# A change to a kernel

A Trainium2 kernel in raw Bass. Each change is traced through the code before it is run; then its result is given, and at the end why.

## The inputs

The reference program's inputs, by name, type and shape:

~~~text
x: float32 [8, 256, 512]
ctx_2048: float32 [8, 256, 512]
mask_Bx1x2048_bf1: bool [8, 1, 512]
L0_xattn_Wq: float32 [256, 256]
L0_xattn_bq: float32 [256]
L0_xattn_Wk: float32 [256, 256]
L0_xattn_bk: float32 [256]
L0_xattn_Wv: float32 [256, 256]
L0_xattn_bv: float32 [256]
L1_xattn_ln1_w: float32 [512]
L1_xattn_ln1_b: float32 [512]
L1_xattn_ln2_w: float32 [512]
L1_xattn_ln2_b: float32 [512]
L1_xattn_maa_x: float32 [512]
L1_xattn_maa_w1: float32 [512, 160]
L1_xattn_maa_w2: float32 [5, 32, 512]
L1_xattn_maa_stack: float32 [1, 5, 512]
L1_xattn_time_decay: float32 [512]
L1_xattn_td_w1: float32 [512, 64]
L1_xattn_td_w2: float32 [64, 512]
L1_xattn_u: float32 [32, 16, 1]
L1_xattn_Wr: float32 [512, 512]
L1_xattn_Wk: float32 [512, 512]
L1_xattn_Wv: float32 [512, 512]
L1_xattn_Wg: float32 [512, 512]
L1_xattn_Wo: float32 [512, 512]
L1_xattn_gn_w: float32 [512]
L1_xattn_gn_b: float32 [512]
L1_xattn_ffn_maa_k: float32 [512]
L1_xattn_ffn_maa_r: float32 [512]
L1_xattn_Wfk: float32 [512, 512]
L1_xattn_Wfr: float32 [512, 512]
L1_xattn_Wfv: float32 [512, 512]
L2_xattn_ln1_scale: float32 [512]
L2_xattn_ln1_offset: float32 [512]
L2_xattn_wq1: float32 [512, 2048]
L2_xattn_bq1: float32 [2048]
L2_xattn_wk1: float32 [512, 2048]
L2_xattn_bk1: float32 [2048]
L2_xattn_wv1: float32 [512, 2048]
L2_xattn_bv1: float32 [2048]
L2_xattn_wo1: float32 [2048, 512]
L2_xattn_bo1: float32 [512]
L2_xattn_bias_k1: float32 [1, 1, 16, 128]
L2_xattn_bias_v1: float32 [1, 1, 16, 128]
L2_xattn_ln2_scale: float32 [512]
L2_xattn_ln2_offset: float32 [512]
L2_xattn_wq2: float32 [512, 2048]
L2_xattn_bq2: float32 [2048]
L2_xattn_wk2: float32 [512, 2048]
L2_xattn_bk2: float32 [2048]
L2_xattn_wv2: float32 [512, 2048]
L2_xattn_bv2: float32 [2048]
L2_xattn_wo2: float32 [2048, 512]
L2_xattn_bo2: float32 [512]
L2_xattn_bias_k2: float32 [1, 1, 16, 128]
L2_xattn_bias_v2: float32 [1, 1, 16, 128]
L2_xattn_ln_mlp_scale: float32 [512]
L2_xattn_ln_mlp_offset: float32 [512]
L2_xattn_w_fc1: float32 [512, 2048]
L2_xattn_b_fc1: float32 [2048]
L2_xattn_w_fc2: float32 [2048, 512]
L2_xattn_b_fc2: float32 [512]
L3_xattn_theta_w: float32 [128, 256]
L3_xattn_theta_b: float32 [128]
L3_xattn_phi_w: float32 [128, 256]
L3_xattn_phi_b: float32 [128]
L3_xattn_g_w: float32 [128, 256]
L3_xattn_g_b: float32 [128]
L3_xattn_w_w: float32 [256, 128]
L3_xattn_w_b: float32 [256]
L3_xattn_bn_gamma: float32 [256]
L3_xattn_bn_beta: float32 [256]
L3_xattn_bn_mean: float32 [256]
L3_xattn_bn_var: float32 [256]
~~~

## The kernel

This version passes the check below. Parts that the changes do not touch are left out, as marked.

~~~python
import itertools
from contextlib import ExitStack
import concourse.bass as bass
from concourse import mybir
B, L, E = 8, 256, 512
P = 128
EC = E // P
LC = L // P
LN_EPS = 1e-5
H0, D0 = 16, L // 16
G0 = 4
HG = H0 // G0
# ... lines 13 to 27 left out
AX = mybir.AxisListType
AHEAD = 128
# ... lines 30 to 32 left out
def layer0(nc, x, xT, ctx, mask_row, mask_col, wqk, qkb, fixed_rows, wv, bv, ident_in, strips, x1T):
    with ExitStack() as stack:
        def sb(name, shape, dt=F32):
            return stack.enter_context(nc.sbuf_tensor("a_" + name, shape, dt))
        sems = []
        def sem(name):
            sems.append(nc.alloc_semaphore("a_" + name))
            return sems[-1]
# ... lines 41 to 43 left out
        PAIRS = HG // 2
        NT = PAIRS * EC
# ... lines 46 to 51 left out
        M8R = sb("m8r", [P, E], U8)
        MBRR = sb("mbrr", [P, E], F32R)
        M8C = sb("m8c", [P, EC], U8)
        MCOL = sb("mcol", [P, EC])
        X = sb("x", [P, LC, E])
        C = sb("ctx", [P, LC, E])
        XH = sb("xh", [P, LC, E], F32R)
        XL = sb("xl", [P, LC, E], F32R)
        CH = sb("ch", [P, LC, E], F32R)
        CL = sb("cl", [P, LC, E], F32R)
# ... lines 62 to 66 left out
        QH = sb("qh", [P, E], F32R)
        QL = sb("ql", [P, E], F32R)
        KH = sb("kh", [P, E], F32R)
        KL = sb("kl", [P, E], F32R)
        QP = sb("qp", [P, G0, PAIRS, E], F32R)
        KP = sb("kp", [P, G0, PAIRS, E], F32R)
# ... lines 73 to 76 left out
        EX = sb("ex", [P, 4, 2, E])
        OT = sb("ot", [P, PAIRS, E])
# ... lines 79 to 82 left out
        MSQ = sb("msq", [P, EC, HG, D0])
        ST = sb("st", [P, 2, L])
        NV = sb("nv", [P, 1])
        RN = sb("rn", [P, 1])
        SUMS = sb("sums", [P, 2, LC])
# ... lines 88 to 93 stand in the diff
        ps = stack.enter_context(nc.psum_tensor("a_ps", [P, 8, 512], F32))
        BT, BM, BO, BX = 0, 4, 6, 7
        fixed_in = dma_sem("fixed_in")
# ... lines 97 to 108 stand in the diff
        m_ps, m_read, nm_ready, nmT_ps, nmT_sb, max_in = [sem(n) for n in ("m_ps", "m_read", "nm_ready", "nmT_ps", "nmT_sb", "max_in")]
        t_ps, ex_ready, w_ps, ot_ready, tr_ps, u_ready, u_read = [sem(n) for n in ("t_ps", "ex_ready", "w_ps", "ot_ready", "tr_ps", "u_ready", "u_read")]
        std_ready = sem("std_ready")
        out_stored, last_stored, passed, out_ready = dma_sem("out_stored"), dma_sem("last_stored"), sem("passed"), sem("out_ready")
        N_IN, N_STATS, N_HEADS = 3 * 16, 2 * 16, HG * 16
# ... lines 114 to 120 stand in the diff
        def head_rows(a):
            return slice(ROWS * a, ROWS * a + ROWS)
        def scratch_rows(s, o, first, count):
            return strips[s, o, first:first + count, :, :].rearrange("r h e -> h r e")
        @block.sync
        def _(sp):
# ... lines 127 to 133 stand in the diff
                sp.dma_start(M8R[:, :], mask_row[b]).then_inc(inputs_in, 16)
            def load_statistics(b):
                sp.wait_ge(stats_read, b + AHEAD)
                sp.sem_inc(passed, 1)
                sp.dma_start(M8C[:, :], mask_col[b]).then_inc(stats_x_in, 16)
                sp.dma_start(XT[:, :, :], xT[b].rearrange("(k p) c -> p k c", p=P)).then_inc(stats_x_in, 16)
# ... lines 140 to 168 left out
            def place_strips(b, g):
                sp.wait_ge(scratch_in[g // 2], (b + 1) * N_SCRATCH + AHEAD)
                sp.sem_inc(passed, 1)
                sp.wait_ge(t_ps, (b * G0 + g - G0 + 1) * NT + AHEAD)
# ... lines 173 to 179 left out
            for dst, src in ((QKB[:, :, :], qkb), (WV, wv), (BVB[:, :], bv), (ID[:, :], ident_in)):
                sp.dma_start(dst, src).then_inc(consts_in, 16)
# ... lines 182 to 228 left out
        def _(pool):
# ... lines 230 to 233 left out
            def cut_x(b):
                pool.wait_ge(x_high, b + 1 + AHEAD)
                pool.sem_inc(passed, 1)
                pool.tensor_tensor(XL[:, :, :], X[:, :, :], XH[:, :, :], ALU.subtract).then_inc(x_low, 1)
            def cut_c(b):
                pool.wait_ge(c_high, b + 1 + AHEAD)
                pool.sem_inc(passed, 1)
                pool.tensor_tensor(CL[:, :, :], C[:, :, :], CH[:, :, :], ALU.subtract).then_inc(c_low, 1)
                pool.drain().then_inc(inputs_read, 1)
            def copy_values(b, g):
                heads = slice(g * HG, (g + 1) * HG)
                pool.wait_ge(vs_ready, b * 2 + 2 + AHEAD)
                pool.sem_inc(passed, 1)
                pool.wait_ge(w_ps, (b * G0 + g - G0 + 1) * NT + AHEAD)
                pool.sem_inc(passed, 1)
                pool.tensor_copy(VF[:, :, heads, 0:D0], VS[:, :, g * CG:(g + 1) * CG].rearrange("p c (h d) -> p c h d", h=HG)).then_inc(v_copied, 1)
            def group_moments(b, g):
# ... lines 251 to 259 left out
                pool.tensor_tensor(var, U[:, s, :, :, D0:], MSQ[:, :, :, :], ALU.subtract).then_inc(u_read, 1)
                pool.drain()
                pool.tensor_scalar(VAR[:, :, cols], VAR[:, :, cols], 0.0, None, ALU.max).then_inc(var_v, 1)
            def normalize(b):
                pool.wait_ge(st_read, b + 1 + AHEAD)
                pool.sem_inc(passed, 1)
                pool.wait_ge(stats_x_in, (b + 1) * N_STATS + AHEAD)
                pool.sem_inc(passed, 1)
                pool.tensor_tensor(XM[:, :, :], XT[:, :, :], ST[:, 0:1, :].broadcast_to([P, EC, L]), ALU.subtract)
                pool.drain().then_inc(stats_read, 1)
# ... lines 270 to 277 left out
                pool.tensor_tensor(XM[:, :, :], XM[:, :, :], MEAN[:, :, :], ALU.add)
                pool.drain()
            def mask_out(b):
                for c in range(EC):
                    pool.tensor_scalar(OUT[:, c, :], XM[:, c, :], MCOL[:, c:c + 1], None, ALU.mult)
# ... lines 283 to 291 stand in the diff
            def group_1(b, prior):
                if prior is not None:
                    shift(prior)
                    mask_out(prior)
                copy_values(b, 2)
                group_moments(b, 0)
                if prior is not None:
                    pool.wait_ge(out_stored, (prior + 1) * 16)
                    pool.sem_inc(passed, 1)
            def group_2(b):
                copy_values(b, 3)
                group_moments(b, 1)
            def group_3(b, more, further=True):
# ... lines 305 to 308 left out
                if more:
                    copy_values(b + 1, 0)
            cut_c(0)
            copy_values(0, 0)
# ... lines 313 to 337 left out
        def _(pe):
# ... lines 339 to 371 left out
            def statistics(b):
                pe.wait_ge(cols_ready, b + 1 + AHEAD)
                pe.wait_ge(u_ready, (b * G0 + 2) * PAIRS + 1 + AHEAD)
                for i, k in itertools.product(range(2), range(LC)):
                    mm = pe.transpose(ps[:, BX, i * L + k * P:i * L + (k + 1) * P], COLS[:, i, k:k + 1].broadcast_to([P, P]), ID[:, :])
                mm.then_inc(st_ps, 1)
            def maxima(b, g, m, bank=BM, waited=0):
# ... lines 379 to 382 left out
                pe.wait_ge(m_read, it * NT + m - waited + AHEAD)
# ... lines 384 to 391 left out
            def scores(b, g, n):
# ... lines 393 to 396 left out
                pe.wait_ge(ex_ready, it * NT + n - 1 + AHEAD)
# ... lines 398 to 402 left out
            def weighted(b, g, n):
                it = b * G0 + g
                p, k = divmod(n, EC)
                if n == 0:
                    pe.wait_ge(v_square, it + 1 + AHEAD)
                    pe.wait_ge(v_copied, it + 1 + AHEAD)
                if k == 0:
                    pe.wait_ge(ot_ready, it * PAIRS + p + AHEAD)
                pe.wait_ge(ex_ready, it * NT + n + 1 + AHEAD)
                for a in range(2):
                    mm = pe.matmul(ps[64 * a:64 * a + VCOLS, BO, :], VF[:, k, g * HG + 2 * p + a, :], EX[:, n % 4, a, :], start=(k == 0),
                                   stop=(k == EC - 1), skip_group_check=True)
                mm.then_inc(w_ps, 1)
# ... lines 416 to 420 left out
            def before(b, g):
                return (b, g - 1) if g > 0 else (b - 1, G0 - 1)
            def group(b, g, left=3, first=False, more=True):
                it = b * G0 + g
                projected = more and g % 2 == 0
                for n in range(NT):
# ... lines 427 to 436 stand in the diff
                        else:
                            pe.wait_ge(u_ready, it * PAIRS - 1 + AHEAD)
                        if g == 0:
                            pe.wait_ge(vs_ready, (b + 1) * 2 + AHEAD)
                        if g == G0 - 1:
                            pe.wait_ge(st_read, b + 1 + AHEAD)
                        turn_maxima(*after(b, g))
                    if n == OLD_PAIR_AT and not first:
# ... lines 445 to 448 left out
                        turn_pair(*before(b, g), 1)
                    if projected and n == QUERIES_AT:
                        if first:
                            pe.wait_ge(nmT_sb, it + 2 + AHEAD)
                        project_queries(b + 1, g // 2)
                    if projected and n == KEYS_AT:
# ... lines 455 to 458 left out
                    if n == PAIR_AT:
# ... lines 460 to 481 left out
            for m in range(NT):
# ... lines 483 to 485 left out
            for m in range(NT):
                maxima(0, 1, m, (BM, BT, BT + 2)[(NT + m) % 3], 2)
            pe.wait_ge(m_read, 2 * NT + AHEAD)
            group(0, 0, first=True)
# ... lines 490 to 493 left out
                group(b + 1, 0)
                group(b + 1, 1)
            group(B - 2, 2)
            group(B - 2, 3)
            group(B - 1, 0, more=False)
# ... lines 499 to 504 stand in the diff
        @block.scalar
        def _(act):
            for s, o in itertools.product(range(2), range(OCT)):
                act.dma_start(strips[s, o, ROW_MASK:, :, :].rearrange("r h e -> r (h e)"), fixed_rows[s]).then_inc(fixed_in, 16)
# ... lines 509 to 511 left out
            def queries(b, o, bank=BX):
                stage_free(b, o)
                act.wait_ge(q_ps, b * OCT + o + 1 + AHEAD)
                act.activation(QH[:, :], ps[:, bank, :], ACT.Identity, bias=QKB[:, 0, o:o + 1]).then_inc(qh_ready, 1)
            def keys(b, o, bank=BX):
                act.wait_ge(k_ps, b * OCT + o + 1 + AHEAD)
                act.activation(KH[:, :], ps[:, bank, :], ACT.Identity, bias=QKB[:, 1, o:o + 1]).then_inc(kh_ready, 1)
            def cut_x(b, k):
                if k == 0:
                    act.wait_ge(inputs_in, (b + 1) * N_IN + AHEAD)
                    act.wait_ge(q_ps, b * OCT + AHEAD)
                mm = act.activation(XH[:, k, :], X[:, k, :], ACT.Copy)
                if k == LC - 1:
                    mm.then_inc(x_high, 1)
            def cut_c(b, k):
                if k == 0:
                    act.wait_ge(inputs_in, (b + 1) * N_IN + AHEAD)
                    act.wait_ge(k_ps, b * OCT + AHEAD)
                    act.wait_ge(v_ps, b * 2 + AHEAD)
                mm = act.activation(CH[:, k, :], C[:, k, :], ACT.Copy)
                if k == LC - 1:
                    mm.then_inc(c_high, 1)
            def square_values(b, g):
                heads = slice(g * HG, (g + 1) * HG)
                act.wait_ge(vs_ready, b * 2 + 2 + AHEAD)
                act.wait_ge(w_ps, (b * G0 + g - G0 + 1) * NT + AHEAD)
                act.activation(VF[:, :, heads, D0:V2C], VS[:, :, g * CG:(g + 1) * CG].rearrange("p c (h d) -> p c h d", h=HG), ACT.Square).then_inc(v_square, 1)
            def take_pair(b, g, p):
# ... lines 540 to 542 left out
                act.activation(OT[:, p, :], ps[:, BO, :], ACT.Copy).then_inc(ot_ready, 1)
            def group(b, g, prior=None, first=False, more=True, further=True):
                it = b * G0 + g
                for n in range(NT):
                    act.wait_ge(t_ps, it * NT + n + 1 + AHEAD)
                    act.wait_ge(w_ps, it * NT + n - 3 + AHEAD)
# ... lines 549 to 575 stand in the diff
                    act.activation(VAR[:, :, :], VAR[:, :, :], ACT.Sqrt).then_inc(std_ready, 1)
            act.wait_ge(wqk_in, 16 + AHEAD)
            act.activation(WH[:, :, :, 1, :], WQK[:, :, :, 1, :], ACT.Copy).then_inc(wk_high, 1)
            for k in range(LC):
                cut_x(0, k)
            for k in range(LC):
                cut_c(0, k)
            act.wait_ge(weights_split, 2 + AHEAD)
            queries(0, 0, BT)
            keys(0, 0, BT + 1)
# ... lines 586 to 591 stand in the diff
            group(0, 1)
            with act.Fori(0, B - 2) as b:
                group(b, 2)
                group(b, 3)
                group(b + 1, 0, prior=b)
                group(b + 1, 1, prior=b)
            group(B - 2, 2)
            group(B - 2, 3, further=False)
            group(B - 1, 0, prior=B - 2, more=False)
            group(B - 1, 1, prior=B - 2, more=False)
            group(B - 1, 2, more=False)
            group(B - 1, 3, more=False, further=False)
            take_pair(B - 1, G0 - 1, 1)
            act.wait_ge(var_v, B * G0 - 1 + AHEAD)
            act.activation(VAR[:, :, 0:(G0 - 1) * CG], VAR[:, :, 0:(G0 - 1) * CG], ACT.Sqrt).then_inc(std_ready, 1)
            act.wait_ge(var_last, 1 + AHEAD)
            act.activation(VAR[:, :, (G0 - 1) * CG:], VAR[:, :, (G0 - 1) * CG:], ACT.Sqrt).then_inc(root_last, 1)
        @block.vector
        def _(dve):
            start_ahead(dve, sems[1::3])
            def mask_rows(b, half):
                cols = slice(half * L, (half + 1) * L)
                if half == 0:
                    dve.wait_ge(inputs_in, (b + 1) * N_IN + AHEAD)
                    dve.wait_ge(scratch_in[1], b * N_SCRATCH + AHEAD)
# ... lines 617 to 645 stand in the diff
            def take_rows(b):
                dve.wait_ge(st_ps, b + 1 + AHEAD)
                dve.tensor_copy(ST[:, :, :], ps[:, BX, :].rearrange("p (s t) -> p s t", s=2)).then_inc(st_read, 1)
            def copy_mask(b):
                dve.wait_ge(stats_x_in, (b + 1) * N_STATS + AHEAD)
# ... lines 651 to 657 left out
            dve.tensor_tensor(WL[:, :, :, 0, :], WQK[:, :, :, 0, :], WH[:, :, :, 0, :], ALU.subtract)
            dve.wait_ge(wk_high, 1 + AHEAD)
            dve.tensor_tensor(WL[:, :, :, 1, :], WQK[:, :, :, 1, :], WH[:, :, :, 1, :], ALU.subtract).then_inc(weights_split, 1)
            dve.wait_ge(x_high, 1 + AHEAD)
            dve.tensor_tensor(XL[:, :, :], X[:, :, :], XH[:, :, :], ALU.subtract).then_inc(x_low, 1)
            dve.wait_ge(consts_in, 4 * 16 + AHEAD)
            dve.tensor_scalar(QKB[:, 0, :], QKB[:, 0, :], float(D0) ** -0.5, None, ALU.mult)
            dve.drain().then_inc(weights_split, 1)
            def queries(b, o, bank=BX):
                dve.wait_ge(scratch_in[1 - o], (b + o) * N_SCRATCH + AHEAD)
                dve.wait_ge(qh_ready, b * OCT + o + 1 + AHEAD)
                dve.scalar_tensor_tensor(QL[:, :], ps[:, bank, :], QKB[:, 0, o:o + 1], QH[:, :], ALU.add, ALU.subtract).then_inc(ql_ready, 1)
            def keys(b, o, bank=BX):
                dve.wait_ge(kh_ready, b * OCT + o + 1 + AHEAD)
                dve.scalar_tensor_tensor(KL[:, :], ps[:, bank, :], QKB[:, 1, o:o + 1], KH[:, :], ALU.add, ALU.subtract).then_inc(kl_ready, 1)
            def take_max(b, g, m, bank=BM):
                it, s = b * G0 + g, g % 2
                p, c = divmod(m, EC)
                dve.wait_ge(m_ps, it * NT + m + 1 + AHEAD)
                dve.tensor_reduce(NM[:, s, :].rearrange("p (h c) -> p h c", h=HG)[:, 2 * p:2 * p + 2, c:c + 1], ps[:, bank:bank + 2, :], AX.X, ALU.max, negate=True)\
                   .then_inc(m_read, 1)
                if m == NT - 1:
# ... lines 680 to 685 left out
            def take_moments(b, g, p):
# ... lines 687 to 689 left out
                dve.reciprocal(DEN[:, p, :, :, :], tile[:, :, :, V2C:V2C + 1])
# ... lines 691 to 701 left out
            def group(b, g, left=3, prior=None, first=False, more=True, further=True):
                for n in range(NT):
# ... lines 704 to 707 left out
                    if left and n == TURN_AT:
                        turned_maxima(*after(b, g))
                    if n == OLD_PAIR_AT and not first:
# ... lines 711 to 714 left out
                    if more and g % 2 == 0 and n == QUERIES_AT:
                        queries(b + 1, g // 2)
                    if more and g % 2 == 0 and n == KEYS_AT:
# ... lines 718 to 720 left out
                    if n == PAIR_AT:
# ... lines 722 to 724 left out
                    if first and n == 0:
                        mask_rows(1, 0)
                    if first and n == 2:
                        mask_rows(1, 1)
                    if g == G0 - 1 and further and n == 1:
# ... lines 730 to 746 stand in the diff
                split = "p c (h d) -> p c h d"
                dve.wait_ge(u_read, B * G0 - 1 + AHEAD)
                dve.drain()
                dve.tensor_tensor(MSQ[:, :, :, :], U[:, s, :, :, 0:D0], U[:, s, :, :, 0:D0], ALU.mult)
                dve.drain()
                dve.tensor_tensor(MSQ[:, :, :, :], U[:, s, :, :, D0:], MSQ[:, :, :, :], ALU.subtract)
                dve.drain()
                dve.tensor_scalar(VAR[:, :, cols].rearrange(split, h=HG), MSQ[:, :, :, :], 0.0, None, ALU.max).then_inc(var_last, 1)
                dve.wait_ge(parts_out, 1 + AHEAD)
                dve.wait_ge(root_last, 1 + AHEAD)
# ... lines 757 to 766 left out
            keys(0, 0, BT + 1)
            queries(0, 1, BT + 2)
            keys(0, 1, BT + 3)
            dve.tensor_copy(WVH[:, :, :], WV)
            dve.drain()
# ... lines 772 to 781 stand in the diff
                take_max(0, 0, m, (BM, BT, BT + 2)[m % 3])
            turned_maxima(0, 0)
            for m in range(NT):
                take_max(0, 1, m, (BM, BT, BT + 2)[(NT + m) % 3])
            group(0, 0, first=True)
            group(0, 1)
            with dve.Fori(0, B - 2) as b:
                group(b, 2)
                group(b, 3)
                group(b + 1, 0, prior=b)
                group(b + 1, 1, prior=b)
            group(B - 2, 2)
            group(B - 2, 3, further=False)
            group(B - 1, 0, prior=B - 2, more=False)
            group(B - 1, 1, left=2, prior=B - 2, more=False)
            group(B - 1, 2, left=1, more=False)
            group(B - 1, 3, left=0, more=False, further=False)
# ... lines 799 to 809 left out
def layer1(nc, x1T, prevs, s0, vecs, w8, maa_w1, maa_w2, td_w1, td_w2, selv, selg, blk, bmc, bb, x2T):
    with ExitStack() as stack:
        def sb(name, shape, dt=F32):
            return stack.enter_context(nc.sbuf_tensor("b_" + name, shape, dt))
        sems = []
        def sem(name):
            sems.append(nc.alloc_semaphore("b_" + name))
            return sems[-1]
# ... lines 818 to 827 left out
        W = sb("w", [P, 8, EC, E])
        W1 = sb("w1", [P, EC, 5 * DM])
        W2 = sb("w2", [P, 5, E])
# ... lines 831 to 838 left out
        VEC = sb("vec", [P, NV1, EC])
# ... lines 840 to 860 left out
        SB = sb("sb", [P, RING, 2, 2, L + 1])
# ... lines 862 to 866 left out
        RS = sb("rs", [P, L])
# ... lines 868 to 884 left out
        consts_in, w1_in, pv_in, memset_done, sel_ready, bo_ready = [sem(n) for n in ("consts_in", "w1_in", "pv_in", "memset_done", "sel_ready", "bo_ready")]
        weights_in = [dma_sem(f"weights_in{w}") for w in range(8)]
        x_in, s0_in, res_in = sem("x_in"), [sem(f"s0_in{i}") for i in range(2)], sem("res_in")
        a_mean, a_xc, a_sq, a_var, a_sd, a_rs, a_xn, a_xp, a_sx, a_z = [sem("a_" + n) for n in ("mean", "xc", "sq", "var", "sd", "rs", "xn", "xp", "sx", "z")]
        h_ps, t_ready, mix_ps, mix_read, xf_ready = [sem(n) for n in ("h_ps", "t_ready", "mix_ps", "mix_read", "xf_ready")]
        pa_ps, pa_read, v_read, rk_ready, w_ready, gt_ready = [sem(n) for n in ("pa_ps", "pa_read", "v_read", "rk_ready", "w_ready", "gt_ready")]
        spread_ps, first_in, a_ready, s_ready, y_ready, y_used, og_ready = [sem(n) for n in ("spread_ps", "first_in", "a_ready", "s_ready", "y_ready", "y_used", "og_ready")]
        gm_ps, gc_ready, gq_ready, gv_ps, gd_ready, gr_ready, bb_ps, gs_ready, gn_ready, gated = \
            [sem(n) for n in ("gm_ps", "gc_ready", "gq_ready", "gv_ps", "gd_ready", "gr_ready", "bb_ps", "gs_ready", "gn_ready", "gated")]
        wo_ps, x1_ready, p_mean, p_xc, p_sq, p_var, p_sd, p_rs, p_xn, p_xp, p_sx = \
            [sem(n) for n in ("wo_ps", "x1_ready", "p_mean", "p_xc", "p_sq", "p_var", "p_sd", "p_rs", "p_xn", "p_xp", "p_sx")]
        fk_in, fr_in, fk_ps, kk_ready, fr_ps, tr_ready, fv_ps, fv_read, out_ready, out_stored = \
            [sem(n) for n in ("fk_in", "fr_in", "fk_ps", "kk_ready", "fr_ps", "tr_ready", "fv_ps", "fv_read", "out_ready", "out_stored")]
# ... lines 898 to 919 left out
        def due_post(slot, first, last=B - 2):
# ... lines 921 to 925 left out
        def _(sp):
# ... lines 927 to 932 left out
            for dst, src in ((SELF, selv), (SELG[:, :, :], selg), (BO[:, 0, :], blk[0]), (BM[:, :], blk[1]), (BMC[:, :, :], bmc), (BB[:, :, :], bb)):
                sp.dma_start(dst, src).then_inc(consts_in, 16)
# ... lines 935 to 1215 left out
        def _(act):
            act.wait_ge(pv_in, 2 * 16 + AHEAD)
            act.wait_ge(memset_done, 1 + AHEAD)
            def pre_stage(slot):
                t = due(slot, ACT_AT["square"])
                if t is not None:
# ... lines 1222 to 1224 left out
                    act.activation(SQA[:, :, :], XCA[:, :, :], ACT.Square).then_inc(a_sq, 1)
                t = due(slot, ACT_AT["root"])
                if t is not None:
                    act.wait_ge(a_var, t + 1 + AHEAD)
                    act.activation(SDA[:, :], half(PF, 1), ACT.Sqrt, bias=EPS[:, 0:1]).then_inc(a_sd, 1)
# ... lines 1230 to 1244 left out
                for name, unit, dst in (("k", U_K, KT), ("r", U_R, RT)):
                    for i in range(2):
                        t = due(slot, ACT_AT[name][i])
                        if t is not None:
# ... lines 1249 to 1255 left out
                            act.activation(dst[:, third(t, i)], both(PA), ACT.Copy).then_inc(pa_read, 1)
# ... lines 1257 to 1260 left out
                for i in range(2):
                    t = due(slot, ACT_AT["tw2"][i])
                    if t is not None:
# ... lines 1264 to 1269 left out
                        act.activation(WT[:, third(t, i)], WT[:, third(t, i)], ACT.Exp, scale=-1.0).then_inc(w_ready, 1)
                for i in range(2):
                    t = due(slot, ACT_AT["bonus"][i])
                    if t is not None:
                        act.wait_ge(pa_ps, t * UNITS + U_BONUS + i + 1 + AHEAD)
                        act.activation(BON[:, 2 * i:2 * i + 2, :], both(PA), ACT.Copy).then_inc(pa_read, 1)
# ... lines 1276 to 1297 left out
            def post_stage(slot):
                s = due_post(slot, ACT_AT["gsquare"])
                if s is not None:
# ... lines 1301 to 1303 left out
                    act.activation(SQB[:, :, :], OG[:, s % 2], ACT.Square).then_inc(gq_ready, 1)
                s = due_post(slot, ACT_AT["groot"])
                if s is not None:
# ... lines 1307 to 1309 left out
                    act.activation(RS[0:NH1, :], half(PB, 0)[0:NH1, :], ACT.Sqrt, bias=EPS[0:NH1, 0:1]).then_inc(gd_ready, 1)
# ... lines 1311 to 1317 left out
                if s is not None:
                    act.wait_ge(p_xc, s + 1 + AHEAD)
                    act.wait_ge(gv_ps, s + 1 + AHEAD)
                    act.activation(SQB[:, :, :], OG[:, s % 2], ACT.Square).then_inc(p_sq, 1)
                s = due_post(slot, ACT_AT["root2"])
                if s is not None:
                    act.wait_ge(p_var, s + 1 + AHEAD)
                    act.activation(SDB[:, :], half(PB, 1), ACT.Sqrt, bias=EPS[:, 0:1]).then_inc(p_sd, 1)
# ... lines 1326 to 1334 left out
                for i in range(2):
                    s = due_post(slot, ACT_AT["fk"][i])
                    if s is not None:
# ... lines 1338 to 1342 left out
                        act.activation(KK[:, 2 * i:2 * i + 2, :], KK[:, 2 * i:2 * i + 2, :], ACT.Square).then_inc(kk_ready, 1)
                for i in range(2):
                    s = due_post(slot, ACT_AT["fr"][i], B - 2 - i)
                    if s is not None:
                        act.wait_ge(fr_ps, s * 2 + i + 1 + AHEAD)
                        act.activation(TR[:, 2 * i:2 * i + 2, :], both(PB), ACT.Tanh, scale=0.5).then_inc(tr_ready, 1)
            def states(b, q):
# ... lines 1350 to 1355 left out
                act.activation(SB[:, quad % RING, :, :, 0].rearrange("p s c -> p c s"),
                               S0[:, b % 2, 2 * i:2 * i + 2, 4 * jq + 2 * a:4 * jq + 2 * a + 2], ACT.Copy).then_inc(first_in, 1)
# ... lines 1358 to 1364 left out
            def last_stages():
# ... lines 1366 to 1368 left out
                act.activation(SQB[:, :, :], OG[:, s % 2], ACT.Square).then_inc(gq_ready, 1)
                act.activation(TR[:, 2:4, :], both(PB), ACT.Tanh, scale=0.5).then_inc(tr_ready, 1)
                act.wait_ge(gv_ps, s + 1 + AHEAD)
                act.wait_ge(bb_ps, s * 2 + AHEAD)
                act.activation(RS[0:NH1, :], half(PA, 0)[0:NH1, :], ACT.Sqrt, bias=EPS[0:NH1, 0:1]).then_inc(gd_ready, 1)
# ... lines 1374 to 1378 left out
                act.activation(SQB[:, :, :], OG[:, s % 2], ACT.Square).then_inc(p_sq, 1)
                act.wait_ge(p_var, s + 1 + AHEAD)
                act.activation(SDB[:, :], half(PF, 0), ACT.Sqrt, bias=EPS[:, 0:1]).then_inc(p_sd, 1)
# ... lines 1382 to 1388 left out
                for i in range(2):
# ... lines 1390 to 1392 left out
                    act.activation(KK[:, 2 * i:2 * i + 2, :], KK[:, 2 * i:2 * i + 2, :], ACT.Square).then_inc(kk_ready, 1)
                for i in range(2):
                    act.wait_ge(fr_ps, s * 2 + i + 1 + AHEAD)
                    act.activation(TR[:, 2 * i:2 * i + 2, :], both(LAST_GATES[i]), ACT.Tanh, scale=0.5).then_inc(tr_ready, 1)
            last_stages()
        @block.gpsimd
        def _(pool):
# ... lines 1400 to 1404 left out
            def pre_stage(slot):
# ... lines 1406 to 1410 left out
                if t is not None and t > 0:
                    pool.wait_ge(a_xp, t + 1 + AHEAD)
                    pool.wait_ge(mix_read, t * 10 + AHEAD)
                    pool.tensor_tensor(SXA[:, :, :], XPA[:, :, 0:L], XPA[:, :, 1:L + 1], ALU.subtract).then_inc(a_sx, 1)
# ... lines 1415 to 1432 left out
            def post_stage(slot):
# ... lines 1434 to 1445 left out
                if s is not None:
# ... lines 1447 to 1449 left out
                    pool.tensor_tensor(SXB[:, :, :], XPB[:, :, 0:L], XPB[:, :, 1:L + 1], ALU.subtract).then_inc(p_sx, 1)
# ... lines 1451 to 1464 left out
        def _(dve):
# ... lines 1466 to 1469 left out
            def constants():
                dve.wait_ge(consts_in, 6 * 16 + AHEAD)
# ... lines 1472 to 1503 left out
            def pre_stage(slot):
                t = due(slot, DVE_AT["mean"])
                if t is not None:
# ... lines 1507 to 1509 left out
                    dve.tensor_tensor(XCA[:, :, :], XA[:, :, :], half(PF, 0).unsqueeze(1).broadcast_to([P, EC, L]), ALU.subtract).then_inc(a_xc, 1)
                t = due(slot, DVE_AT["inverse"])
                if t is not None:
                    dve.wait_ge(a_sd, t + 1 + AHEAD)
                    dve.reciprocal(SDA[:, :], SDA[:, :]).then_inc(a_rs, 1)
# ... lines 1515 to 1519 left out
                if t is not None:
                    if t == 0:
                        dve.wait_ge(a_xp, 1 + AHEAD)
                        dve.tensor_tensor(SXA[:, :, :], XPA[:, :, 0:L], XPA[:, :, 1:L + 1], ALU.subtract).then_inc(a_sx, 1)
# ... lines 1524 to 1552 left out
            def post_stage(slot):
                for i in range(2):
                    s = due_post(slot, DVE_AT["gm"][i])
                    if s is not None:
                        dve.wait_ge(gm_ps, s * 2 + i + 1 + AHEAD)
                        dve.tensor_tensor(OG[:, s % 2, 2 * i:2 * i + 2, :], OG[:, s % 2, 2 * i:2 * i + 2, :],
                                          both(PB), ALU.subtract).then_inc(gc_ready, 1)
                s = due_post(slot, DVE_AT["ginverse"])
                if s is not None:
                    dve.wait_ge(gd_ready, s + 1 + AHEAD)
                    dve.reciprocal(RS[0:NH1, :], RS[0:NH1, :]).then_inc(gr_ready, 1)
# ... lines 1564 to 1578 left out
                if s is not None:
                    dve.wait_ge(p_mean, s + 1 + AHEAD)
                    dve.wait_ge(gated, s + 1 + AHEAD)
                    dve.tensor_tensor(OG[:, s % 2], XB[:, :, :], half(PB, 0).unsqueeze(1).broadcast_to([P, EC, L]), ALU.subtract).then_inc(p_xc, 1)
                s = due_post(slot, DVE_AT["inverse2"])
                if s is not None:
                    dve.wait_ge(p_sd, s + 1 + AHEAD)
                    dve.reciprocal(SDB[:, :], SDB[:, :]).then_inc(p_rs, 1)
# ... lines 1587 to 1623 left out
            def last_stages():
                r, s = B - 2, B - 1
                for i in range(2):
                    dve.wait_ge(gm_ps, s * 2 + i + 1 + AHEAD)
                    dve.tensor_tensor(OG[:, s % 2, 2 * i:2 * i + 2, :], OG[:, s % 2, 2 * i:2 * i + 2, :],
                                      both(LAST_BANKS[i]), ALU.subtract).then_inc(gc_ready, 1)
                dve.wait_ge(gd_ready, s + 1 + AHEAD)
                dve.reciprocal(RS[0:NH1, :], RS[0:NH1, :]).then_inc(gr_ready, 1)
# ... lines 1632 to 1654 left out
                dve.tensor_tensor(OG[:, s % 2], XL[:, :, :], half(PA, 0).unsqueeze(1).broadcast_to([P, EC, L]), ALU.subtract).then_inc(p_xc, 1)
                dve.wait_ge(p_sd, s + 1 + AHEAD)
                dve.wait_ge(p_sq, s + 1 + AHEAD)
                dve.reciprocal(SDB[:, :], SDB[:, :]).then_inc(p_rs, 1)
# ... lines 1659 to 1661 left out
                dve.tensor_tensor(SXB[:, :, :], XPB[:, :, 0:L], XPB[:, :, 1:L + 1], ALU.subtract).then_inc(p_sx, 1)
# ... lines 1663 to 1686 left out
def layer2(nc, x2T, ctxT, wq, wk, wv, heads, value_rows, part_mask, chunk_mask, downs, fc1, fc1_b, vec2, x3T, held):
    with ExitStack() as stack:
        def sb(name, shape, dt=F32):
            return stack.enter_context(nc.sbuf_tensor("c_" + name, shape, dt))
        sems = []
        def sem(name):
            sems.append(nc.alloc_semaphore("c_" + name))
            return sems[-1]
# ... lines 1695 to 1704 left out
        VEC = sb("vec", [P, 3, 3, EC])
# ... lines 1706 to 1721 left out
        RS = sb("rs", [P, 4])
# ... lines 1723 to 1743 left out
        S = {n: sem(n) for n in names.split()}
# ... lines 1745 to 1749 left out
        piece_in = [sem(f"piece_in{i}") for i in range(6)]
        piece_high = [sem(f"piece_high{i}") for i in range(6)]
        piece_cut = [sem(f"piece_cut{i}") for i in range(6)]
        rows_in = [sem(f"rows_in{i}") for i in range(2)]
# ... lines 1754 to 1900 left out
        def _(pool):
# ... lines 1902 to 1906 left out
            def cut(slot, count):
                pool.wait_ge(piece_high[slot], count + 1 + AHEAD)
                pool.sem_inc(passed, 1)
                pool.tensor_tensor(piece(WL, slot), piece(WR, slot), piece(WH, slot), ALU.subtract).then_inc(piece_cut[slot], 1)
# ... lines 1911 to 1920 left out
            def sum_squares(n):
                pool.wait_ge(sq_ready, (n + 1) * EC + AHEAD)
                pool.sem_inc(passed, 1)
                pool.tensor_tensor(SQ[:, 0, :], SQ[:, 0, :], SQ[:, 1, :], ALU.add)
                pool.tensor_tensor(SQ[:, 2, :], SQ[:, 2, :], SQ[:, 3, :], ALU.add)
                pool.drain()
                pool.tensor_tensor(SQ[:, 0, :], SQ[:, 0, :], SQ[:, 2, :], ALU.add).then_inc(sqs_ready, 1)
            def norm_low(n, ks):
                for k in ks:
                    pool.wait_ge(h_high, n * EC + k + 1 + AHEAD)
                    pool.sem_inc(passed, 1)
                    pool.tensor_tensor(HL[:, k, :], H[:, k, :], HH[:, k, :], ALU.subtract).then_inc(h_ready, 1)
# ... lines 1933 to 1978 left out
        def _(pe):
# ... lines 1980 to 2090 left out
            pe.wait_ge(consts_in, 6 * 16 + AHEAD)
# ... lines 2092 to 2199 left out
        def _(act):
            for dst, src in ((VEC[:, :, :, :], vec2), (HC[:, :, :], heads), (ID[:, :], held.ident_in), (FB[:, :, 0], fc1_b), (PMASK[:, :], part_mask),
                             (CMASK[:, :, :], chunk_mask)):
                act.dma_start(dst, src).then_inc(consts_in, 16)
# ... lines 2204 to 2215 left out
            def norm_full(n):
                for k in range(EC):
                    scale, bias = VEC[:, n % 3, V2_NW, k:k + 1], VEC[:, n % 3, V2_NB, k:k + 1]
# ... lines 2219 to 2282 left out
            for t in range(B):
# ... lines 2284 to 2293 left out
                def head(h4, c, at=None):
                    u, v = c % 2, c // 2
                    N = t * H2 + h4 * 4 + c
                    for i in range(4):
# ... lines 2298 to 2308 left out
                        act.activation(PR[:, i, 0:L + 1], ps[:, BS + 1 - i % 2, 0:L + 1], ACT.Exp, bias=NMS[:, i:i + 1], scale=float(K2) ** -0.5,
                                       accum_out=RS[:, i:i + 1])\
# ... lines 2311 to 2587 left out
        def sb(name, shape):
            return stack.enter_context(nc.sbuf_tensor("h_" + name, shape, F32))
# ... lines 2590 to 2603 left out
def layer3(nc, x3T, ctx, held, out):
    with ExitStack() as stack:
        def sb(name, shape, dt=F32):
            return stack.enter_context(nc.sbuf_tensor("d_" + name, shape, dt))
        def sem(name):
            return stack.enter_context(nc.semaphore("d_" + name))
        WT, WPG, BPG, WW, VEC, ID = held.wt, held.wpg, held.bpg, held.ww, held.vec, held.ident
        EPS = sb("eps", [P, 1])
        BN = sb("bn", [P, 2, 2])
        X = sb("x", [P, LC, E])
# ... lines 2614 to 2858 left out
~~~

## The check

Each version is built for the chip and then run in the instruction-level simulator with its race detector on. The run must end, and the outputs must be finite and agree with the reference within bounds. A version can fail by a data race, a semaphore race, a deadlock, NaN or inf, wrong values, a read of memory that it has not written, or a refusal by the build. The simulator fills memory that was never written with NaN and refuses most reads of bytes that still belong to an earlier tile.

## Change 1, to the kernel above

~~~diff
--- before.py
+++ after.py
@@ -88,6 +88,7 @@
         COLS = sb("cols", [P, 2, LC])
         MSQ_X = sb("msq_x", [P, LC])
         XS = sb("xs", [P, 2, E])
+        JUNK = sb("junk", [P, E])
         OUT = XQ
         WQK = EX[:, 0, :, :].rearrange("p a (b c d) -> p a b c d", b=LC, c=2)
         WV = XQ[:, 0:LC, :]
@@ -97,12 +98,13 @@
         scratch_in = [sem("scratch_in%d" % o) for o in range(OCT)]
         strips_in = [sem("strips_in%d" % g) for g in range(G0)]
         N_SCRATCH, N_STRIPS = 7 * 16, 4 * 16
-        consts_in, inputs_in, stats_x_in, memset_done, inputs_read, mask_read, stats_read = [sem(n) for n in ("consts_in", "inputs_in", "stats_x_in", "memset_done", "inputs_read", "mask_read", "stats_read")]
+        consts_in, inputs_in, stats_x_in, memset_done, inputs_read, stats_read = [sem(n) for n in ("consts_in", "inputs_in", "stats_x_in", "memset_done", "inputs_read", "stats_read")]
         x_high, x_low, c_high, c_low = [sem(n) for n in ("x_high", "x_low", "c_high", "c_low")]
         mask_ready, weights_split, cols_ready = sem("mask_ready"), sem("weights_split"), sem("cols_ready")
         wqk_in, wk_high, wv_split, parts_out = [sem(n) for n in ("wqk_in", "wk_high", "wv_split", "parts_out")]
-        x_summed, x_squared = sem("x_summed"), sem("x_squared")
-        var_x, root_x, var_v, var_last, root_last = [sem(n) for n in ("var_x", "root_x", "var_v", "var_last", "root_last")]
+        x_summed, x_squared, counted = sem("x_summed"), sem("x_squared"), sem("counted")
+        rn_ready = sem("rn_ready")
+        root_x, var_v, var_last, root_last = [sem(n) for n in ("root_x", "var_v", "var_last", "root_last")]
         q_ps, k_ps, qh_ready, kh_ready, ql_ready, kl_ready = [sem(n) for n in ("q_ps", "k_ps", "qh_ready", "kh_ready", "ql_ready", "kl_ready")]
         v_ps, vs_ready, pads_ready, v_square, v_copied = [sem(n) for n in ("v_ps", "vs_ready", "pads_ready", "v_square", "v_copied")]
         st_ps, st_read = sem("st_ps"), sem("st_read")
@@ -114,7 +116,7 @@
         stack.callback(nc.all_engine_barrier)
         stack.callback(lambda: nc.clear_and_free_semaphores(sems))
         block = stack.enter_context(nc.Block())
-        TURN_AT, OLD_PAIR_AT, QUERIES_AT, KEYS_AT, PAIR_AT = 1, 2, 3, 5, 6
+        TURN_AT, OLD_PAIR_AT, QUERIES_AT, KEYS_AT, PAIR_AT = 1, 2, 3, 4, 6
         VALUES_AT, STATS_AT = (5, 7), 7
         def after(b, g, by=1):
             return (b, g + by) if g + by < G0 else (b + 1, g + by - G0)
@@ -127,7 +129,9 @@
             def load_inputs(b):
                 sp.wait_ge(inputs_read, b + AHEAD)
                 sp.sem_inc(passed, 1)
-                sp.wait_ge(mask_read, b + AHEAD)
+                sp.wait_ge(x_summed, b * LC + AHEAD)
+                sp.sem_inc(passed, 1)
+                sp.wait_ge(counted, b + AHEAD)
                 sp.sem_inc(passed, 1)
                 sp.dma_start(X[:, :, :], x[b].rearrange("(k p) t -> p k t", p=P)).then_inc(inputs_in, 16)
                 sp.dma_start(C[:, :, :], ctx[b].rearrange("(k p) t -> p k t", p=P)).then_inc(inputs_in, 16)
@@ -283,9 +287,9 @@
                 pool.drain().then_inc(out_ready, 1)
                 pool.dma_start(x1T[b], OUT[:, :, :]).then_inc(out_stored, 16)
             def group_0(b, prior, more=True):
-                copy_values(b, 1)
                 if more:
                     cut_c(b + 1)
+                copy_values(b, 1)
                 if prior is not None:
                     group_moments(prior, G0 - 1)
                     spread_out(prior)
@@ -427,10 +431,10 @@
                     scores(b, g, n)
                     if left > 1:
                         maxima(*after(b, g, 2), n)
-                    if n > 0:
-                        weighted(b, g, n - 1)
+                    if n > 1:
+                        weighted(b, g, n - 2)
                     elif not first:
-                        weighted(*before(b, g), NT - 1)
+                        weighted(*before(b, g), NT - 2 + n)
                     if left and n == TURN_AT:
                         if first:
                             pe.wait_ge(nmT_sb, it + 1 + AHEAD)
@@ -499,6 +503,7 @@
             group(B - 1, 1, left=2, more=False)
             group(B - 1, 2, left=1, more=False)
             group(B - 1, 3, left=0, more=False)
+            weighted(B - 1, G0 - 1, NT - 2)
             weighted(B - 1, G0 - 1, NT - 1)
             pe.wait_ge(u_ready, B * G0 * PAIRS - 1 + AHEAD)
             turn_pair(B - 1, G0 - 1, 1)
@@ -549,27 +554,50 @@
                     act.activation(EX[:, n % 4, :, :], ps[:, BT + 2 * (n % 2):BT + 2 * (n % 2) + 2, :], ACT.Exp).then_inc(ex_ready, 1)
                     if g == 0 and n == 0 and not first:
                         square_values(b, 0)
-                    if n == 0 and not first:
+                    if g == 0 and more and n == 0:
+                        cut_c(b + 1, 0)
+                        cut_c(b + 1, 1)
+                    if n == 1 and not first:
                         if g > 0:
                             take_pair(b, g - 1, 1)
                         else:
                             take_pair(b - 1, G0 - 1, 1)
-                    if g == 0 and more and n in (1, 2):
-                        cut_c(b + 1, n - 1)
                     if n == 6 and g + 1 < G0:
                         square_values(b, g + 1)
-                    if g == 0 and n == QUERIES_AT:
-                        roots(b, prior)
+                    if g == 2 and more and n in (1, 2):
+                        square_inputs(b + 1, n - 1)
+                    if g == 1 and more and n == 4:
+                        count_valid(b + 1)
                     if more and g % 2 == 0 and n == QUERIES_AT:
                         queries(b + 1, g // 2)
-                    if n == 4:
+                    if n == 5:
                         take_pair(b, g, 0)
                     if more and g % 2 == 0 and n == KEYS_AT:
                         keys(b + 1, g // 2)
+                    if g == G0 - 1 and more and n == 3:
+                        column_moments(b + 1)
+                    if g == 0 and n == 5:
+                        roots(b, prior)
                     if g == G0 - 1 and n in (5, 6) and further:
                         cut_x(b + 2, n - 5)
+            def count_valid(b):
+                act.wait_ge(inputs_in, (b + 1) * N_IN + AHEAD)
+                act.activation(JUNK[:, :], M8R[:, :], ACT.Copy, accum_out=NV[:, :]).then_inc(counted, 1)
+            def column_moments(b):
+                act.wait_ge(rn_ready, b + 1 + AHEAD)
+                act.wait_ge(x_squared, (b + 1) * LC + AHEAD)
+                act.wait_ge(st_ps, b + AHEAD)
+                act.activation(COLS[:, :, :], SUMS[:, :, :], ACT.Copy, scale=RN[:, 0:1])
+                act.drain()
+                act.activation(MSQ_X[:, :], COLS[:, 0, :], ACT.Square)
+                act.drain()
+                for k in range(LC):
+                    act.activation(COLS[:, 1, k:k + 1], MSQ_X[:, k:k + 1], ACT.Relu, scale=-1.0, bias=COLS[:, 1, k:k + 1])
+                act.drain()
+            def square_inputs(b, k):
+                act.wait_ge(x_summed, b * LC + k + 1 + AHEAD)
+                act.activation(XS[:, k, :], XS[:, k, :], ACT.Square, accum_out=SUMS[:, 1, k:k + 1]).then_inc(x_squared, 1)
             def roots(b, prior):
-                act.wait_ge(var_x, b + 1 + AHEAD)
                 act.activation(COLS[:, 1, :], COLS[:, 1, :], ACT.Sqrt, bias=EPS[:, 0:1]).then_inc(root_x, 1)
                 if prior is not None:
                     act.wait_ge(var_v, (prior + 1) * G0 + AHEAD)
@@ -586,6 +614,10 @@
             queries(0, 1, BT + 2)
             keys(0, 1, BT + 3)
             square_values(0, 0)
+            count_valid(0)
+            for k in range(LC):
+                square_inputs(0, k)
+            column_moments(0)
             for k in range(LC):
                 cut_x(1, k)
             group(0, 0, first=True)
@@ -617,29 +649,13 @@
                 mm = dve.tensor_scalar(MBRR[:, cols], M8R[:, cols], -NEG, NEG, ALU.mult, ALU.add)
                 if half == 1:
                     mm.then_inc(mask_ready, 1)
-            def count_valid(b):
-                dve.tensor_reduce(NV[:, :], M8R[:, :], AX.X, ALU.add)
-                dve.drain().then_inc(mask_read, 1)
             def sum_inputs(b, k):
                 if k == 0:
                     dve.wait_ge(inputs_in, (b + 1) * N_IN + AHEAD)
                 dve.tensor_tensor_reduce(XS[:, k, :], X[:, k, :], M8R[:, :], 1.0, 0.0, ALU.mult, ALU.add, SUMS[:, 0, k:k + 1]).then_inc(x_summed, 1)
-            def sum_squares(b, k):
-                dve.wait_ge(x_summed, b * LC + k + 1 + AHEAD)
-                dve.tensor_tensor_reduce(XS[:, k, :], XS[:, k, :], XS[:, k, :], 1.0, 0.0, ALU.mult, ALU.add, SUMS[:, 1, k:k + 1]).then_inc(x_squared, 1)
-            def column_moments(b):
-                dve.wait_ge(x_squared, (b + 1) * LC + AHEAD)
-                dve.reciprocal(RN[:, :], NV[:, :])
-                dve.drain()
-                dve.tensor_scalar(COLS[:, :, :], SUMS[:, :, :], RN[:, 0:1], None, ALU.mult)
-                dve.drain()
-                dve.tensor_tensor(MSQ_X[:, :], COLS[:, 0, :], COLS[:, 0, :], ALU.mult)
-                dve.drain()
-                dve.tensor_tensor(MSQ_X[:, :], COLS[:, 1, :], MSQ_X[:, :], ALU.subtract)
-                dve.drain()
-                dve.tensor_scalar(MSQ_X[:, :], MSQ_X[:, :], 0.0, None, ALU.max)
-                dve.drain()
-                dve.tensor_copy(COLS[:, 1, :], MSQ_X[:, :]).then_inc(var_x, 1)
+            def count_inverse(b):
+                dve.wait_ge(counted, b + 1 + AHEAD)
+                dve.reciprocal(RN[:, :], NV[:, :]).then_inc(rn_ready, 1)
             def inverse_root(b):
                 dve.wait_ge(root_x, b + 1 + AHEAD)
                 dve.reciprocal(COLS[:, 1, :], COLS[:, 1, :]).then_inc(cols_ready, 1)
@@ -730,17 +746,15 @@
                         mask_rows(b + 2, 0)
                     if g == G0 - 1 and further and n == 3:
                         mask_rows(b + 2, 1)
-                    if g == 1 and more and n in (0, 4):
-                        sum_inputs(b + 1, n // 4)
-                    if g == 1 and more and n in (3, 5):
-                        sum_squares(b + 1, n // 4)
+                    if g == 1 and more and n == NT - 1:
+                        sum_inputs(b + 1, 0)
                     if g == 2 and more and n == 0:
-                        count_valid(b + 1)
+                        sum_inputs(b + 1, 1)
                     if g == 2 and n == 1:
                         copy_mask(b)
-                    if g == G0 - 1 and more and n == 4:
-                        column_moments(b + 1)
-                    if g == 0 and n == 6:
+                    if g == 2 and more and n == 1:
+                        count_inverse(b + 1)
+                    if g == 1 and n == 6:
                         inverse_root(b)
             def last_output():
                 s, cols = (B * G0 - 1) % 2, slice((G0 - 1) * CG, G0 * CG)
@@ -772,10 +786,7 @@
             dve.tensor_tensor(WVL[:, :, :], WV, WVH[:, :, :], ALU.subtract).then_inc(wv_split, 1)
             for k in range(LC):
                 sum_inputs(0, k)
-            for k in range(LC):
-                sum_squares(0, k)
-            count_valid(0)
-            column_moments(0)
+            count_inverse(0)
             take_values(0, 0, BO)
             take_values(0, 1)
             for m in range(NT):
~~~

### Trace

1. The diff, in order.
 - New SBUF tensor JUNK [P, E] F32.
 - Semaphores: mask_read and var_x go; counted and rn_ready come.
 - KEYS_AT moves from 5 to 4.
 - load_inputs waits on x_summed and counted instead of mask_read.
 - Pool group_0 calls cut_c before copy_values.
 - PE group lags `weighted` by two steps, with one more tail call.
 - ACT group moves cut_c, take_pair and roots, and adds square_inputs, count_valid and column_moments (NV, SUMS, COLS, MSQ_X, XS, JUNK).
 - ACT prologue gains the same three calls, after square_values(0, 0).
 - DVE loses count_valid, sum_squares and column_moments, and gains count_inverse (RN).
 - DVE group and DVE prologue are rescheduled.

2. JUNK adds 512 * 4 = 2048 bytes per partition. The full total cannot be formed from the printed lines, and the growth is small. JUNK is only written, by `act.activation(JUNK[:, :], M8R[:, :], ACT.Copy, accum_out=NV[:, :])`. Between two such writes column_moments drains ACT, so the write-after-write is ordered.

3. load_inputs(b) now needs x_summed >= 2b and counted >= b. For b=2 that means sum_inputs(1, 1), in DVE group (0,2) n=0, and count_valid(1), in ACT group (0,1) n=4. M8R has three readers: mask_rows, sum_inputs and count_valid. On DVE, mask_rows(1, ·) stands in group (0,0), before sum_inputs(1, ·), and the Trainium skill gives VectorE a strict FIFO queue. X is covered by x_summed, plus inputs_read from pool's drain after cut_c. The first consumer of load 2 is mask_rows(2, 0) in DVE group (0,3) n=1, later than all of these. No cycle here.

4. PE lag. For n=0, not first, `weighted(*before(b, g), NT - 2 + n)` gives index 6; n=1 gives 7; n=2 gives 0; n=7 gives 5. The tail adds 6 before 7. All eight indices run once per group, in order. EX has four slots and ACT's exp n waits w_ps >= it*NT+n-3, so slot n%4 is free once entry n-4 is consumed. PE reaches weighted n-4 at its step n-2, after scores(n-2), so exp n is not blocked by a later score.

5. take_pair(·, 1) needs index 7 of the previous group, which PE issues at its n=1; ACT takes it at n=1, after exp 1. weighted(7) waits ex_ready for the previous group's last exp only. Pair 0 ends at index 3, issued at PE n=5; ACT takes it at n=5. PE's index 4 at n=6 waits ot_ready for that pair, which ACT posts after exp 5. The steps interlock without a cycle.

6. SUMS, XS, RN and NV in the steady loop. Does sum_inputs(b+1, 0) in DVE group (b,1) n=7 overwrite SUMS while column_moments(b) reads it? DVE has run inverse_root(b) at n=6, waiting root_x >= b+1, which ACT posts after column_moments(b) and its drains. The same wait covers RN (rewritten at (b,2) n=1) and XS. NV is rewritten by count_valid(b+1) after ACT waited rn_ready >= b+1 in column_moments(b). COLS is guarded by `act.wait_ge(st_ps, b + AHEAD)`. All ordered.

7. column_moments itself. Scaling by RN[:, 0:1] is a per-partition pointer scale. MSQ_X is the square of the mean; Relu(-MSQ_X + COLS[:, 1]) equals the former max(difference, 0). The in-place bias column has the output's own [P, 1] shape. Drains separate the dependent ACT instructions, and roots then adds EPS under Sqrt. The arithmetic agrees.

8. The prologue, where ACT and DVE now depend on each other both ways. ACT's printed order after keys(0, 1, BT + 3) is:
 `square_values(0, 0)`
 `count_valid(0)`
 `square_inputs(0, k)` for k = 0, 1
 `column_moments(0)`.
 DVE's printed order after wv_split is:
 `sum_inputs(0, k)` for k = 0, 1
 `count_inverse(0)`
 `take_values(0, 0, BO)`
 `take_values(0, 1)`.

9. What does square_values(0, 0) wait for? `act.wait_ge(vs_ready, b * 2 + 2 + AHEAD)` with b=0 is 2 + 128 = 130, two increments above the starting 128. Its second wait, w_ps >= (0 - 4 + 1)*8 + 128 = 104, is met at the start.

10. Who posts vs_ready? The body of take_values is left out. The count of two per batch, also in PE's `vs_ready, (b + 1) * 2`, matches the two take_values calls for batch 0. VS is filled from the value projection in PSUM. The Trainium skill states that GpSimd and DMA cannot touch PSUM and that TensorE writes only to PSUM, so ACT or DVE must fill it. ACT's prologue before square_values(0, 0) holds casts, queries and keys, none of which makes VS. That leaves DVE's take_values.

11. What does count_inverse(0) wait for? `dve.wait_ge(counted, b + 1 + AHEAD)` is 129. The only printed increment of counted is the `.then_inc(counted, 1)` in ACT's count_valid. ACT's first count_valid is count_valid(0), which stands behind square_values(0, 0).

12. Running it: DVE finishes sum_inputs(0, 1), reaches count_inverse(0) with counted = 128 and stops. ACT finishes keys(0, 1), reaches square_values(0, 0) with vs_ready = 128 and stops at 130. DVE can post vs_ready only past count_inverse(0); ACT can post counted only past square_values(0, 0). Could another engine break this? No printed line of PE, pool or SP posts either one. In the old code count_valid(0) and column_moments(0) ran on DVE before take_values and needed nothing from ACT's later prologue, so the cycle is new.

13. Weighing. The steady-state accesses close through root_x, rn_ready, counted and x_summed. The prologue cycle between counted and vs_ready does not depend on timing: both instruction orders are fixed. It comes before the main groups and before any output, so no wrong output value can appear first, and the new accesses ahead of it are ordered. The residual doubt is the unprinted take_values body. The forecast is a hang in the prologue, ACT at vs_ready and DVE at counted.

Verdict before the run: it deadlocks (chance of passing: 4 in 100).

### Result

The version deadlocked.

~~~text
DeadlockException: Deadlock detected!
simulate(): machine quiescent with 26 timeline(s) still parked — deadlock:
  core 0 I-130: parked on SemWait { wait: SyncWait { sync_type: semaphore, id: 126, ant_name: Some("a_counted"), wait_mode: sem_ge_imm, wait_value: Some(129), wait_reg: None }, receive_overhead_ns: 0 }
  core 0 I-2438: parked on SemWait { wait: SyncWait { sync_type: semaphore, id: 139, ant_name: Some("a_vs_ready"), wait_mode: sem_ge_imm, wait_value: Some(130), wait_reg: None }, receive_overhead_ns: 4 }
  core 0 I-3241: parked on SemWait { wait: SyncWait { sync_type: semaphore, id: 126, ant_name: Some("a_counted"), wait_mode: sem_ge_imm, wait_value: Some(129), wait_reg: None }, receive_overhead_ns: 7 }
  core 0 I-518: parked on SemWait { wait: SyncWait { sync_type: semaphore, id: 139, ant_name: Some("a_vs_ready"), wait_mode: sem_ge_imm, wait_value: Some(130), wait_reg: None }, receive_overhead_ns: 8 }
  core 0 I-911: parked on SemWait { wait: SyncWait { sync_type: semaphore, id: 146, ant_name: Some("a_m_read"), wait_mode: sem_ge_imm, wait_value: Some(129), wait_reg: None }, receive_overhead_ns: 29 }
[cut]
~~~

## Trying a fix

Steps 8 to 12 already found this fault. In the message, `a_vs_ready` at 130 is the wait of `square_values(0, 0)`, and `a_counted` at 129 is the wait of `count_inverse(0)`; each poster stands behind the other's wait.

~~~diff
--- before.py
+++ after.py
@@ -614,9 +614,9 @@
             queries(0, 1, BT + 2)
             keys(0, 1, BT + 3)
-            square_values(0, 0)
             count_valid(0)
             for k in range(LC):
                 square_inputs(0, k)
             column_moments(0)
+            square_values(0, 0)
             for k in range(LC):
                 cut_x(1, k)
~~~

With `square_values(0, 0)` last, ACT posts counted and x_squared from loaded inputs and x_summed alone. DVE then passes `count_inverse(0)`, posts rn_ready and goes on to `take_values`, which likely posts vs_ready. No semaphore count or space changes, and v_square still precedes `group(0, 0)`. The remaining risk is a second fault that the early stop hid: a later wait among left-out lines, or the race detector's view of COLS, SUMS or M8R in the rescheduled groups. Chance of passing: 85 in 100.

The patched version passed the check.

The pass confirms that the moved `square_values(0, 0)` ends the circular wait; the patched version was not run on a chip. The patch cures the fault. The message shows each of the two waits twice; by the printed waits the other two fit `copy_values(0, 0)` on Pool and `load_inputs(1)` on SP, which are held up by the cycle and are no part of it. The squaring now also stands behind `column_moments(0)` and its waits. By the printed lines, moving `count_inverse(0)` behind `take_values(0, 1)` on DVE would break this cycle too; that was not run, and the body of `take_values` is left out. The rescheduled hunks passed together, and no run tested one alone.

## Why change 1 failed

The deciding rule rests on the Trainium skill, "Trainium Architecture — The Big Picture": each engine has its own instruction stream and meets the others only through semaphores. Its waits are met in stream order, so a post that stands behind a wait comes only after that wait is met. In the old kernel DVE counted for itself with its own `count_valid(0)`, so its prologue needed no later ACT post before the values. A chip would hang too, since both orders are fixed in the instruction streams.

The trace in hindsight. The forecast of a deadlock was right. Steps 8 to 12 decided it, and they hold. Step 10 rested on the left-out body of `take_values` and reached DVE by elimination; the deadlock and the pass of the patched version bear it out. The steady-state conclusions of steps 3 to 7 agree with the patched version passing with those hunks unchanged.

To carry over. When work moves from one engine to another, list the waits of the in-order streams involved and check that the new post does not stand behind a wait that can be met, directly or through other engines, only after the waiting engine has passed its wait for that post.
